# A change to a kernel

A Trainium2 kernel in raw Bass. Each change is traced through the code before it is run; then its result is given, and at the end why.

## The inputs

From the reference program:

~~~python
kernel_name = 'mk_adj_resnorm_d4_adj_r2_0249e4'
~~~

The reference program's inputs, by name, type and shape:

~~~text
x: float32 [8, 1024, 128]
adj: float32 [1024, 1024]
L0_gnn_weight: float32 [128, 128]
L0_gnn_bias: float32 [128]
L1_gnn_q: float32 [128, 128]
L1_gnn_k: float32 [128, 128]
L1_gnn_v: float32 [128, 128]
L2_gnn_g_w: float32 [257]
L2_gnn_g_b: float32 []
L2_gnn_weight: float32 [128, 128]
L2_gnn_bias: float32 [128]
L3_gnn_weight: float32 [3, 1, 128, 128]
L3_gnn_bias: float32 [1, 1, 128]
~~~

## The kernel

This version passes the check below. Parts that the changes do not touch are left out, as marked.

~~~python
import concourse.bass as bass
from concourse import mybir
from contextlib import ExitStack
import numpy as np
F32 = mybir.dt.float32
F16 = mybir.dt.float16
U32 = mybir.dt.uint32
ALU = mybir.AluOpType
ACT = mybir.ActivationFunctionType
AX = mybir.AxisListType
B, N, D = 8, 1024, 128
P = 128
C = N // P
HALF = 512
# ... lines 15 to 37 left out
V_CHUNKS = 5
# ... lines 39 to 41 left out
class Count:
# ... lines 43 to 52 left out
    def end(self):
        assert self.n == self.per, (self.n, self.per)
# ... lines 55 to 57 left out
def adj_resnorm(nc, x, adj, adj_t, w_first, w2, w3, rows, out):
    ctx = ExitStack()
    with ctx:
# ... lines 61 to 66 left out
        adjT = sb("adjT", [P, C, N])
        a_hi = sb("a_hi", [P, C, N], F16)
        a_lo = sb("a_lo", [P, C, N], F16)
        d_hi = sb("d_hi", [P, N], F16)
        d_lo = sb("d_lo", [P, N], F16)
        ident = sb("ident", [P, P])
        ident_up = sb("ident_up", [P, P], F16)
        ones = sb("ones", [P, P])
        w2_sb = sb("w2_sb", [P, D])
        w0s, ms, vs, w2s = (sb(n_, [P, 2, D], F16) for n_ in ("w0s", "ms", "vs", "w2s"))
        w3s = sb("w3s", [P, 3, 2, D], F16)
# ... lines 78 to 84 left out
        deg, dis, dis2, root_deg, eps_deg, r_scale, q_scale = (sb(n_, [P, C]) for n_ in ("deg", "dis", "dis2", "root_deg", "eps_deg", "r_scale", "q_scale"))
# ... lines 86 to 88 left out
        x0s = sb("x0s", [P, 2, C, D], F16)
        yT = sb("yT", [P, 2, N], F16)
        x1T = sb("x1T", [P, 2, N], F16)
        xts = (x1T, sb("x1Tb", [P, 2, N], F16))
        gs = (sb("g", [P, 2, N], F16), sb("gb_", [P, 2, N], F16))
        rs = sb("rs", [P, 2, N], F16)
        vhis = (sb("vhi", [P, C, AVW], F16), sb("vhib", [P, C, AVW], F16))
        vhss = (sb("vhs", [P, C, AVW], F16), sb("vhsb", [P, C, AVW], F16))
        vlos = (sb("vlo", [P, C, D], F16), sb("vlob", [P, C, D], F16))
        att = sb("att", [P, RING, N])
        p_hi, p_lo = sb("p_hi", [P, RING, N], F16), sb("p_lo", [P, RING, N], F16)
        xas = (sb("xa", [P, C, D]), sb("xb1", [P, C, D]))
        qT, kT, w0_sb, v_sb, m_sb = (xas[1][:, j] for j in range(5))
        x2s = sb("x2s", [P, 2, C, D], F16)
        one_sj = sb("one_sj", [P, C, 3], F16)
# ... lines 104 to 111 left out
        xq = sb("xq", [P, 2, N], F16)
        pq = sb("pq", [P, C, D])
        u = sb("u", [P, C, D])
        outb = sb("outb", [P, C, D])
        stats = sb("stats", [P, 5, C, 2, 3])
        pair = sb("pair", [P, C, 2])
        minus_half = sb("minus_half", [P, C])
        small = sb("small", [P, 5, 8, C])
        rsum, rinv = sb("rsum", [P, 9]), sb("rinv", [P, C])
        junk = att[:].rearrange("p r n -> p (r n)").bitcast(F16)
        row_bufs = [t[:].rearrange("p c d -> p (c d)") for t in (pq, u, tmp)]
        row_bufs.append(x2s[:].rearrange("p a c d -> p (a c d)").bitcast(F32))
        r0 = ps("r0", [P, N])
        r1 = ps("r1", [P, N])
        av = ps("av", [P, 3, HALF])
        m7 = ps("m7", [P, HALF])
        r2 = av[:].rearrange("p a n -> p (a n)")[:, 0:N]
        def cd(ap):
            return ap.rearrange("p (c d) -> p c d", c=C)
        z_all = Stage(x3, xq, rs, pq, u, outb, r0)
        z_end = Stage(cd(att[:, 0]), x1T, p_hi[:, 0:2], cd(att[:, 1]), cd(att[:, 2]), cd(att[:, 3]), r1)
        names = ("w_in bc_in wq_in iu_ok x_in x1_in ident_ok const_ok m_cp w3_c m_mm w_max w_sum w_red w_ok wj_c "
                 "dg_mm dg_hi dg_lo adj_hi adj_lo adj_up deg_ok sc_ok b3_ok "
                 "norm_sq norm_r dis_ok x_max x_sum x_st x_hi x_lo "
                 "y0_mm y0_hi y0_lo p0_mm e0_c e0 x1t_mm x1t_hi x1t_lo g_mm g_hi g_lo v_mm v_hi v_s v_lo "
                 "s_mm th ex pm ph pl av_mm e1a e1a_c x2_hi sj_c e1b "
                 "xx_mm xb_c xb_ok y2_mm y2_hi y2_lo rr_mm p2_mm l2_c x3t_mm x3t_hi x3t_lo "
                 "r_mm r_hi r_lo p_mm p_cp u_mm u_ok t_mm q_ok q_hi q_lo o_mm fa f_c stored").split()
        names += [f"ln{k_}{end}" for k_ in range(4) for end in ("", "_r", "_v", "_a")]
        S = {n_: sem(n_) for n_ in names}
# ... lines 142 to 144 left out
        def half(h):
            return slice(h * HALF, (h + 1) * HALF)
# ... lines 147 to 149 left out
            return slice(h * C // 2, (h + 1) * C // 2)
        def is_first(i, n):
            return isinstance(i, int) and i == n
        def x0_of(b):
            return outb if b == 1 else x0
# ... lines 155 to 161 stand in the diff
        def _(sp):
            sp.dma_start(x0[:], x[0]).then_inc(S["x_in"], 16)
            for c in range(C):
                sp.dma_start(adjT[:, c, :], adj_t[chunk(c)]).then_inc(adj_in[c], 16)
                if c == 0:
                    sp.dma_start(xas[1][:, 0:4], w_first).then_inc(S["wq_in"], 16)
            sp.dma_start(x0_of(1)[:], x[1]).then_inc(S["x1_in"], 16)
            sp.dma_start(bias[:], rows.partition_broadcast(P)).then_inc(S["bc_in"], 16)
            for c in range(C):
                if c == len(row_bufs):
                    sp.dma_start(w2_sb[:], w2).then_inc(S["w_in"], 16)
                    sp.dma_start(w3_sb, w3).then_inc(S["w_in"], 16)
                if c >= len(row_bufs):
                    sp.wait_ge(S["deg_ok"], c - len(row_bufs) + 1)
                sp.dma_start(row_bufs[c % len(row_bufs)], adj[chunk(c)]).then_inc(row_in[c], 16)
# ... lines 177 to 187 left out
            for h, (first, end) in enumerate(END_PARTS):
                sp.wait_ge(S["ln3_v"], h + 1)
                sp.wait_ge(S["ln3_a"], B + h)
                sp.dma_start(out_v[B - 1][:, first:end], z_end.outb[:, first:end]).then_inc(S["stored"], 16)
            sp.wait_ge(S["stored"], 16 * (B + 1))
        @block.gpsimd
        def _(pool):
# ... lines 195 to 202 left out
            def norm_root(k_, b):
                pool.wait_ge(S[f"ln{k_}"], LN_LINKS[k_] * b + LN_ARG[k_])
                inverse_root(small[:, k_, ROOT], small[:, k_, ARG]).then_inc(S[f"ln{k_}_r"], 1)
            def row_root(b):
                pool.wait_ge(S["e0_c"], row_links(b + 1))
# ... lines 208 to 217 stand in the diff
                if i >= 2:
                    norm_root(3, i - 2)
                norm_root(1, i)
                row_root(i + 1)
                norm_root(0, i + 1)
# ... lines 223 to 225 left out
            norm_root(2, B - 2)
            norm_root(3, B - 3)
            norm_root(2, B - 1)
            norm_root(3, B - 2)
            for h, part in enumerate(END_PARTS):
                hc = slice(*part)
# ... lines 232 to 235 left out
        def _(act):
            def copy(dst, src, scale=1.0, **more):
                return nc.scalar.activation(dst, src, ACT.Copy, scale=scale, **more)
            def x0_hi(b):
                act.wait_ge(S["x_st"], 5 * (b + 1))
                copy(x0s[:, 0], x0_of(b)[:], xinv[:]).then_inc(S["x_hi"], 1)
            for c in range(C):
                act.wait_ge(adj_in[c], 16)
                if c < C - 1:
                    copy(a_hi[:, c], adjT[:, c], ADJ_UP).then_inc(S["adj_hi"], 1)
                else:
                    for h in range(2):
                        copy(a_hi[:, c, half(h)], adjT[:, c, half(h)], ADJ_UP).then_inc(S["adj_hi"], 1)
                if c == 0:
                    x0_hi(0)
                if c == 1:
                    act.wait_ge(S["m_mm"], 1)
                    copy(m_sb, m7[:, 2 * P:3 * P]).then_inc(S["m_cp"], 1)
            def scale_adj(first, last_):
                for c in range(first, last_):
                    act.wait_ge(S["adj_lo"], c + 1 if c < C - 1 else C + 1)
                    copy(adjT[:, c], adjT[:, c], LO_UP * P_UP).then_inc(S["adj_up"], 1)
            def degrees(first, last_):
                for c in range(first, last_):
                    act.wait_ge(row_in[c], 16)
                    copy(junk[:, c * N:(c + 1) * N], row_bufs[c % len(row_bufs)], accum_out=deg[:, c:c + 1]).then_inc(S["deg_ok"], 1)
            def bias_rows():
                act.wait_ge(S["bc_in"], 16)
                act.wait_ge(S["sc_ok"], 1)
                for c in range(C):
                    l_ = copy(b3_rows[:, c], b3_bc[:], root_deg[:, c:c + 1])
                l_.then_inc(S["b3_ok"], 1)
            def norm(k_, b, t, first, end=C):
                act.wait_ge(S[f"ln{k_}"], LN_LINKS[k_] * (b + 1))
                for j in range(first, end):
                    l_ = nc.scalar.activation(t[:, j], t[:, j], ACT.Identity, scale=small[:, k_, ROOT, j:j + 1],
                                              bias=small[:, k_, SHIFT, j:j + 1])
                if end == C:
                    l_.then_inc(S[f"ln{k_}_a"], 1)
            def copy_x2(b):
                act.wait_ge(S["ln1_v"], b + 1)
                act.wait_ge(S["ln1_a"], b + 1)
                if not is_first(b, 0):
                    act.wait_ge(S["y2_mm"], 2 * b)
                copy(x2s[:, 0], xas[b % 2][:], X_UP).then_inc(S["x2_hi"], 1)
            def y2_hi(b, h):
                act.wait_ge(S["y2_mm"], 2 * b + h + 1)
                copy(yT[:, 0, half(h)], y2_src(b, h), Y2_DOWN).then_inc(S["y2_hi"], 1)
            def x3t_hi(z, b, h):
                act.wait_ge(S["x3t_mm"], 2 * b + h + 1)
                copy(z.xq[:, 0, half(h)], z.acc[:, half(h)], X_UP).then_inc(S["x3t_hi"], 1)
            def r_hi(z, b, h):
                act.wait_ge(S["r_mm"], 2 * b + h + 1)
                for j in range(h * C // 2, (h + 1) * C // 2):
                    l_ = copy(z.gr[:, 0, chunk(j)], r2[:, chunk(j)], r_scale[:, j:j + 1])
                l_.then_inc(S["r_hi"], 1)
            def p_copy(z, b):
                act.wait_ge(S["p_mm"], b + 1)
                copy(z.pq[:], cd(z.acc[:]), R_DOWN * Q_DOWN).then_inc(S["p_cp"], 1)
            def q_hi(z, b, h):
# ... lines 296 to 298 left out
                for j in range(h * C // 2, (h + 1) * C // 2):
                    l_ = copy(z.xq[:, 0, chunk(j)], z.pq[:, j], q_scale[:, j:j + 1])
                l_.then_inc(S["q_hi"], 1)
            def y0_hi(b, h, src):
                act.wait_ge(S["y0_mm"], 2 * b + h + 1)
                copy(yT[:, 0, half(h)], src, Y0_DOWN).then_inc(S["y0_hi"], 1)
            def x1t_hi(b, src):
                for h in range(2):
                    act.wait_ge(S["x1t_mm"], 2 * b + h + 1)
                    copy(xts[b % 2][:, 0, half(h)], src[:, half(h)], X_UP).then_inc(S["x1t_hi"], 1)
            def g_hi(b, src):
                for h in range(2):
                    act.wait_ge(S["g_mm"], 2 * b + h + 1)
                    copy(gs[b % 2][:, 0, half(h)], src[:, half(h)], W_DOWN).then_inc(S["g_hi"], 1)
            def v_hi(b, src):
                for h in range(2):
                    act.wait_ge(S["v_mm"], 2 * b + h + 1)
                    copy(vhis[b % 2][:, half_chunks(h), 0:D], cd(src[:])[:, half_chunks(h)], W_DOWN).then_inc(S["v_hi"], 1)
            def v_scaled(b):
                act.wait_ge(S["v_hi"], 2 * (b + 1))
                copy(vhss[b % 2][:, :, 0:D], vhis[b % 2][:, :, 0:D], 1.0 / LO_UP).then_inc(S["v_s"], 1)
            def exponent(i, t):
# ... lines 321 to 324 left out
                dst = (r1, r0)[(t + (i == 0)) % 2]
                nc.scalar.activation(att[:, s], dst[:], ACT.Tanh, scale=c_tanh).then_inc(S["th"], 1)
                act.wait_ge(S["th"], t8 + t + 1)
                nc.scalar.activation(att[:, s], att[:, s], ACT.Exp, scale=TANH_CAP).then_inc(S["ex"], 1)
            def p_hi_part(i, t):
# ... lines 330 to 333 left out
                copy(p_hi[:, s], att[:, s], 1.0 / LO_UP).then_inc(S["ph"], 1)
            def row_squares(b, h):
                act.wait_ge(S["e0_c"], row_links(b) + 2 + h)
                for j in range(h * C // 2, (h + 1) * C // 2):
                    l_ = nc.scalar.activation(tmp[:, j], xas[b % 2][:, j], ACT.Square, accum_out=small[:, 4, 0, j:j + 1])
                l_.then_inc(S["norm_sq"], 1)
            def start():
                scale_adj(0, 3)
                y0_hi(0, 0, r1[:, half(0)])
                y0_hi(0, 1, r1[:, half(1)])
                degrees(0, 3)
                x0_hi(1)
                for h in range(2):
                    act.wait_ge(S["dg_mm"], h + 1)
                    copy(d_hi[:, half(h)], r0[:, half(h)], 1.0 / ADJ_UP).then_inc(S["dg_hi"], 1)
                scale_adj(3, C)
                degrees(3, 6)
                act.wait_ge(S["p0_mm"], 2)
                y0_hi(1, 0, m7[:])
                norm(0, 0, xas[0], V_CHUNKS)
                x1t_hi(0, r1)
                degrees(6, 7)
                g_hi(0, r2)
                y0_hi(1, 1, av[:, 2])
# ... lines 358 to 376 stand in the diff
                        norm(1, 0, xas[0], V_CHUNKS)
                        copy_x2(0)
# ... lines 379 to 384 stand in the diff
                    if t >= 1:
                        p_hi_part(i, t - 1)
                    if t == 5 and i < B - 1:
                        act.wait_ge(S["p0_mm"], 2 * (i + 1))
                        y2_hi(i - 1, 0)
# ... lines 390 to 400 stand in the diff
                if last:
                    norm(3, i - 2, outb, 0, C // 2)
                    act.wait_ge(S["o_mm"], 2 * (i - 1))
                for h in range(2):
                    x3t_hi(z_all, i - 1, h)
                y0_hi(i + 1, 1, r1[:, half(1)])
                r_hi(z_all, i - 1, 0)
                if last:
# ... lines 409 to 413 left out
                norm(1, i, xas[i % 2], V_CHUNKS)
                q_hi(z_all, i - 1, 0)
                if last:
                    norm(3, i - 2, outb, C // 2)
                copy_x2(i)
                q_hi(z_all, i - 1, 1)
                norm(0, i + 1, xas[(i + 1) % 2], V_CHUNKS)
                x1t_hi(i + 1, r1)
                g_hi(i + 1, r2)
                v_hi(i + 1, r1)
                v_scaled(i + 1)
# ... lines 425 to 430 left out
            xa = xas[(B - 1) % 2]
# ... lines 432 to 437 left out
            def last_x2(h):
                act.wait_ge(S["ln1_v"], B + h)
                act.wait_ge(S["ln1_a"], B + h)
                copy(x2s[:, 0, half_chunks(h)], xa[:, half_chunks(h)], X_UP).then_inc(S["x2_hi"], 1)
            y2_hi(B - 2, 0)
            last_norm(0)
            y2_hi(B - 2, 1)
# ... lines 445 to 447 left out
            norm(2, B - 2, x3, V_CHUNKS)
            act.wait_ge(S["p2_mm"], B - 1)
            for h in range(2):
                y2_hi(B - 1, h)
# ... lines 452 to 458 left out
            norm(3, B - 3, outb, 0)
            norm(2, B - 1, z_end.x3, V_CHUNKS)
# ... lines 461 to 469 left out
            norm(3, B - 2, outb, 0)
            for h, (first, end) in enumerate(END_PARTS):
                act.wait_ge(S["ln3"], LN_LINKS[3] * (B - 1) + 2 * LN_ARG[3] + 1 + h)
                for j in range((first + end) // 2, end):
# ... lines 474 to 477 left out
        def _(dve):
# ... lines 479 to 489 left out
            def ln_arg(k_, b, cs=slice(0, C), at=None, before=0):
# ... lines 491 to 511 left out
                ch.end()
# ... lines 513 to 520 left out
            def ln_norm(k_, b, t):
                dve.wait_ge(S[f"ln{k_}"], LN_LINKS[k_] * (b + 1))
                sm = small[:, k_]
                for j in range(V_CHUNKS):
# ... lines 525 to 528 left out
            nc.vector.memset(x1T[:, 0, half(0)], 1.0)
            nc.vector.memset(vhis[0][:, :, D:D + 1], 1.0)
            nc.vector.memset(vhss[0][:, :, D:D + 1], 1.0 / LO_UP).then_inc(S["const_ok"], 1)
            def x0_max(b):
                if b == 1:
                    dve.wait_ge(S["x1_in"], 16)
                else:
                    dve.wait_ge(S["x_in"], 16 * max(b, 1))
                nc.vector.tensor_reduce(xmax[:], x0_of(b)[:].rearrange("p c d -> p (c d)"), AX.X, ALU.max,
                                        apply_absolute_value=True).then_inc(S["x_max"], 1)
            def x0_scale_read(b):
                dve.wait_ge(S["x_sum"], b + 1)
                ts(xpow[:], m7[:, 4:5], MIN_MAX, None, ALU.max).then_inc(S["x_st"], 1)
            def x0_scales(b):
                ch = Count(dve, S["x_st"], b, 5)
                ch.n = 1
                ch.wait()
                ch.link(ts(xpow[:].bitcast(U32), xpow[:].bitcast(U32), POW2_MASK, None, ALU.bitwise_and))
                ch.link(nc.vector.reciprocal(xinv[:], xpow[:]))
                ch.mark(ts(c_y0[:], xpow[:], 1.0 / SUM_UP, None, ALU.mult))
                ch.mark(ts(xinv[:], xinv[:], SUM_UP, None, ALU.mult))
                ch.end()
            def x0_lo(b):
                dve.wait_ge(S["x_hi"], b + 1)
                stt(x0s[:, 1], x0_of(b)[:], xinv[:], x0s[:, 0], ALU.mult, ALU.subtract).then_inc(S["x_lo"], 1)
            dve.wait_ge(S["ident_ok"], 3)
            ts(ident_up[:], ident[:], ADJ_UP, None, ALU.mult).then_inc(S["iu_ok"], 1)
            x0_max(0)
            x0_scale_read(0)
            x0_scales(0)
            w_ch = Count(dve, S["w_red"], 0, 20)
# ... lines 560 to 567 left out
            def third_layer_weights():
# ... lines 569 to 574 left out
                ch.end()
            def later_max():
                weights_max(3, (w2_sb[:], w3c.rearrange("p k d -> p (k d)")))
            def weights_scale(part, cs):
                n_ = cs.stop - cs.start
                dve.wait_ge(S["w_sum"], part + 1)
                w_ch.link(ts(wpow[:, cs], m7[:, 3 * P:3 * P + n_], MIN_MAX, None, ALU.max))
                w_ch.link(ts(wpow[:, cs].bitcast(U32), wpow[:, cs].bitcast(U32), POW2_MASK, None, ALU.bitwise_and))
                w_ch.link(nc.vector.reciprocal(winv[:, cs], wpow[:, cs]))
                w_ch.link(ts(winv[:, cs], winv[:, cs], SUM_UP, None, ALU.mult))
# ... lines 585 to 592 left out
            def weights_split(*which):
                parts = ((w0_sb, w0s[:, 0], w0s[:, 1]), (m_sb, ms[:, 0], ms[:, 1]),
                         (v_sb, vs[:, 0], vs[:, 1]), (w2_sb[:], w2s[:, 0], w2s[:, 1]),
                         (w3c, w3s[:, :, 0], w3s[:, :, 1]))
                for j in which:
# ... lines 598 to 613 stand in the diff
                parts = [slice(0, N)] if c < C - 1 else [half(0), half(1)]
                for n_, part in enumerate(parts):
                    dve.wait_ge(S["adj_hi"], c + 1 + n_)
                    stt(a_lo[:, c, part], adjT[:, c, part], ADJ_UP, a_hi[:, c, part], ALU.mult,
                        ALU.subtract).then_inc(S["adj_lo"], 1)
                if c == 0:
                    x0_lo(0)
                if c == 2:
                    first_max()
                if c == 4:
                    weights_scale(0, slice(0, 3))
                    first_coefs()
                    weights_split(0)
            def row_scales():
                dve.wait_ge(S["dis_ok"], 1)
                tt(dis2[:], dis[:], dis[:], ALU.mult)
                stt(r_scale[:], dis[:], -R_DOWN, dis[:], ALU.mult, ALU.mult)
                stt(q_scale[:], dis[:], -1.0, dis[:], ALU.mult, ALU.mult)
                ts(eps_deg[:], deg[:], EPS, None, ALU.mult)
                nc.vector.memset(vhis[1][:, :, D:D + 1], 1.0)
                nc.vector.memset(vhss[1][:, :, D:D + 1], 1.0 / LO_UP)
                tt(root_deg[:], deg[:], dis[:], ALU.mult).then_inc(S["sc_ok"], 1)
# ... lines 636 to 638 left out
            def y2_lo(b, h):
                split_lo(yT[:, 1, half(h)], y2_src(b, h), Y2_DOWN, yT[:, 0, half(h)], "y2", 2 * b + h + 1)
# ... lines 641 to 643 left out
            def sums(b):
# ... lines 645 to 649 left out
                ch.end()
# ... lines 651 to 655 left out
            def l2_rank_one(ch, z, b):
                ch.wait()
                for j in range(C):
                    l_ = stt(z.x3[:, j], tmp[:, 0], sig[:, j:j + 1], xas[b % 2][:, j], ALU.mult, ALU.add)
# ... lines 660 to 663 left out
            def l2_end(ch, z, b):
                dve.wait_ge(S["p2_mm"], b + 1)
                ch.link(stt(z.x3[:], cd(z.acc[:]), c_l2, z.x3[:], ALU.mult, ALU.add))
                ch.end()
            def x3t_lo(z, b, h):
                split_lo(z.xq[:, 1, half(h)], z.acc[:, half(h)], X_UP, z.xq[:, 0, half(h)], "x3t", 2 * b + h + 1)
# ... lines 670 to 675 left out
            def u_part(z, b):
                dve.wait_ge(S["u_mm"], b + 1)
                if is_first(b, 0):
# ... lines 679 to 692 left out
            def end_sum(b, h):
                hc = half_chunks(h)
                dve.wait_ge(S["o_mm"], 2 * b + h + 1)
                stt(u[:, hc], cd(r0[:])[:, hc], c_o, u[:, hc], ALU.mult, ALU.add).then_inc(S["fa"], 1)
            def row_sums(b):
# ... lines 698 to 704 left out
                ch.end()
            def attention_residual(b, j):
                o = (j % 3) * AVW
                xa = xas[b % 2]
# ... lines 709 to 711 left out
            def sj_step(ch, b, step, low=True):
                if step == 0:
                    dve.wait_ge(S["ln1_a"], b + 1 + is_first(b, B - 1))
                    dve.wait_ge(S["ln1_v"], b + 1 + is_first(b, B - 1))
                    ch.link(tt(tmp[:], xas[b % 2][:], row(wj_bc[:]), ALU.mult))
# ... lines 717 to 719 left out
                if step == 2:
                    ch.link(tt(tmp[:], xas[b % 2][:], row(wi_bc[:]), ALU.mult))
                    if low:
                        sj_low()
                if step == 3:
                    ch.link(nc.vector.tensor_reduce(sig[:], tmp[:], AX.X, ALU.add))
                    ch.link(ts(sig[:], sig[:], wr_gb[:, 1:2], None, ALU.add))
                    ch.end()
            def x2_lo(b):
                dve.wait_ge(S["x2_hi"], b + 1)
                stt(x2s[:, 1], xas[b % 2][:], X_UP, x2s[:, 0], ALU.mult, ALU.subtract).then_inc(S["e1b"], 1)
# ... lines 731 to 738 left out
            def y0_lo(b, h, src):
                split_lo(yT[:, 1, half(h)], src, Y0_DOWN, yT[:, 0, half(h)], "y0", 2 * b + h + 1)
            def x1t_lo(b, src):
                for h in range(2):
                    split_lo(xts[b % 2][:, 1, half(h)], src[:, half(h)], X_UP, xts[b % 2][:, 0, half(h)], "x1t", 2 * b + h + 1)
            def g_lo(b, src):
                for h in range(2):
                    split_lo(gs[b % 2][:, 1, half(h)], src[:, half(h)], W_DOWN, gs[b % 2][:, 0, half(h)], "g", 2 * b + h + 1)
# ... lines 747 to 750 left out
            class Rows:
                def __init__(self, b):
                    self.b, self.xa = b, xas[b % 2]
# ... lines 754 to 770 left out
                def arg(self):
# ... lines 772 to 779 left out
                    ch.end()
# ... lines 781 to 786 left out
            def start():
                rows = Rows(0)
                rows.begin()
                x0_max(1)
                y0_lo(0, 0, r1[:, half(0)])
                y0_lo(0, 1, r1[:, half(1)])
                dve.wait_ge(S["bc_in"], 16)
                rows.y_half(0, r1[:])
                x0_scale_read(1)
                x0_scales(1)
# ... lines 797 to 800 left out
                x0_lo(1)
                for h in range(2):
                    split_lo(d_lo[:, half(h)], r0[:, half(h)], 1.0 / ADJ_UP, d_hi[:, half(h)], "dg", h + 1)
                third_layer_weights()
                rows.residual()
                ln_begin(0, 0, xas[0])
                weights_split(1, 2)
                later_max()
                ln_shift(0, 0)
# ... lines 810 to 818 stand in the diff
                rows.y_half(1, r2)
                dve.wait_ge(S["adj_up"], C)
# ... lines 821 to 835 stand in the diff
                        ln_begin(0, 1, xas[1])
# ... lines 837 to 860 stand in the diff
                p_lo_part(1, 2)
# ... lines 862 to 875 stand in the diff
                mask(1, 7)
                p_lo_part(1, 6)
                p_lo_part(1, 7)
                y2_lo(0, 0)
                sj_step(sj_ch, 0, 2, False)
# ... lines 881 to 892 stand in the diff
                if i > 2:
                    dve.wait_ge(S["stored"], 16 * (i - 2))
                stt(outb[:], u[:], 0.0, x3[:], ALU.max, ALU.add).then_inc(S["f_c"], 1)
            def front(i):
                nxt = i < B - 1
                l2_ch = Count(dve, S["l2_c"], i - 1, L2_LINKS)
                sums_read(i - 1, m7)
                if nxt:
                    x0_scale_read(i + 1)
                sums(i - 1)
                mask(i, 0)
                l2_read(l2_ch, i - 1, m7)
                if nxt:
                    x0_scales(i + 1)
                for t in range(1, C):
# ... lines 908 to 914 left out
                    if t == 5 and nxt:
                        y2_lo(i - 1, 0)
                p_lo_part(i, C - 1)
                if nxt:
                    x0_lo(i + 1)
                return l2_ch
            def back(i, l2_ch):
# ... lines 922 to 929 stand in the diff
                l2_end(l2_ch, z_all, i - 1)
                ln_begin(2, i - 1, x3)
                if last:
                    ln_arg(3, i - 2)
                row_sums(i)
# ... lines 935 to 938 left out
                y0_lo(i + 1, 0, r1[:, half(0)])
                if last:
# ... lines 941 to 951 left out
                y0_lo(i + 1, 1, r1[:, half(1)])
# ... lines 953 to 971 left out
                x1t_lo(i + 1, r1)
                sj_step(sj_ch, i, 2)
                end_sum(i - 1, 0)
                g_lo(i + 1, r2)
                v_lo(i + 1, r1)
                if i + 2 < B:
                    x0_max(i + 2)
# ... lines 979 to 984 left out
            xa = xas[(B - 1) % 2]
# ... lines 986 to 1006 left out
            y2_lo(B - 2, 0)
            last_norm(0)
            last_norm(1)
            y2_lo(B - 2, 1)
            last_x2_lo(0)
            last_x2_lo(1)
            l2_ch = Count(dve, S["l2_c"], B - 2, L2_LINKS)
# ... lines 1014 to 1024 left out
            y2_lo(B - 1, 0)
            y2_lo(B - 1, 1)
# ... lines 1027 to 1030 left out
            l2_ch = Count(dve, S["l2_c"], B - 1, L2_LINKS)
# ... lines 1032 to 1068 left out
            def end_part(h, first, end):
                hc = slice(first, end)
# ... lines 1071 to 1075 left out
                chunk_stats(END, z.outb, range(first, end)).then_inc(S["ln3"], 1)
                ln_arg(3, B - 1, hc, END, LN_ARG[3] * h)
            def end_norm(h, first, end):
                dve.wait_ge(S["ln3_r"], B + h)
                sm = small[:, END, :, first:end]
# ... lines 1081 to 1083 left out
                for j in range(first, (first + end) // 2):
# ... lines 1085 to 1087 left out
            for h, part in enumerate(END_PARTS):
                end_part(h, *part)
# ... lines 1090 to 1092 left out
        def _(pe):
# ... lines 1094 to 1101 left out
            mm(m7[:, 4:5], ones[:], xmax[:], start=True, stop=True).then_inc(S["x_sum"], 1)
# ... lines 1103 to 1105 left out
            mm(m7[:, 2 * P:3 * P], qT, kT, start=True, stop=True).then_inc(S["m_mm"], 1)
# ... lines 1107 to 1129 left out
            def laplacian_part(dst, src, h, first, end):
                for j in range(h * C // 2, (h + 1) * C // 2):
                    for m in range(first, end):
# ... lines 1133 to 1135 left out
            def adj_x0(h, first=0, last_=C, dst=r1, at=None, loops=True):
                own = [m for m in range(C) if m // (C // 2) == h]
                order = own + [m for m in range(C) if m not in own]
                base = h * HALF
                for n_ in range(first, last_):
                    m = order[n_]
                    if m in own and loops:
                        ends = (base, m * P, (m + 1) * P, base + HALF)
                        pieces = [(a, e) for a, e in zip(ends, ends[1:]) if a < e]
                        for x_part, hi, lo in ((0, a_hi, d_hi), (0, a_lo, d_lo), (1, a_hi, d_hi)):
                            for a, e in pieces:
                                src = lo[:, a:e] if a == m * P else hi[:, m, a:e]
                                l_ = mm(dst[:, a:e], x0s[:, x_part, m], src, start=(n_ == 0 and x_part == 0 and hi is a_hi and a == base),
                                        stop=False, skip_group_check=True)
                        continue
                    l_ = split_product(dst[:, half(h if at is None else at)], x0s[:, 0, m], x0s[:, 1, m], a_hi[:, m, half(h)],
                                       a_lo[:, m, half(h)], n_ == 0, n_ == C - 1)
                    if m in own:
                        for part in range(2):
                            mm(dst[:, chunk(m if at is None else m % (C // 2))], x0s[:, part, m], ident_up[:], start=False, stop=False,
                               skip_group_check=True)
                if last_ == C:
                    l_.then_inc(S["y0_mm"], 1)
            def loop_blocks():
                for h in range(2):
                    for m in range(h * C // 2, (h + 1) * C // 2):
                        dst = r0[:, chunk(m)]
# ... lines 1163 to 1166 left out
            def adj_x2_part(b, part, dst=None):
                h, m0 = part // 4, 2 * (part % 4)
                if part == 4 and dst is None:
                    pe.wait_ge(S["y2_lo"], 2 * b + 1)
                dst = m7[:] if dst is None else dst[:, half(h)]
                for m in range(m0, m0 + 2):
                    l_ = split_product(dst, x2s[:, 0, m], x2s[:, 1, m], a_hi[:, m, half(h)], a_lo[:, m, half(h)],
                                       m == 0, m == C - 1)
                if part % 4 == 3:
                    l_.then_inc(S["y2_mm"], 1)
# ... lines 1177 to 1186 left out
            def weights_sum(part, first, end):
                pe.wait_ge(S["w_max"], end)
                mm(m7[:, 3 * P:3 * P + end - first], ones[:], wmax[:, first:end], start=True, stop=True).then_inc(S["w_sum"], 1)
            pe.wait_ge(S["x_lo"], 1)
            for c in range(C):
                if c == 3:
                    weights_sum(0, 0, 3)
                for h in range(2):
                    if h == 0 or c == C - 1:
                        pe.wait_ge(S["adj_lo"], c + h + 1)
                    l_ = split_product(r1[:, half(h)], x0s[:, 0, c], x0s[:, 1, c], a_hi[:, c, half(h)], a_lo[:, c, half(h)],
                                       c == 0, c == C - 1)
                    if c // (C // 2) == h:
                        for part in range(2):
                            l_ = mm(r1[:, chunk(c)], x0s[:, part, c], ident_up[:], start=False, stop=False, skip_group_check=True)
                    if c == C - 1:
                        l_.then_inc(S["y0_mm"], 1)
# ... lines 1204 to 1206 left out
            def row_max_sum(b):
                pe.wait_ge(S["x_max"], b + 1)
                mm(m7[:, 4:5], ones[:], xmax[:], start=True, stop=True).then_inc(S["x_sum"], 1)
            def x1_t(b, dst):
                pe.wait_ge(S["ln0_v"], b + 1)
                transpose_half(dst, xas[b % 2], 0).then_inc(S["x1t_mm"], 1)
                pe.wait_ge(S["ln0_a"], b + 1)
                transpose_half(dst, xas[b % 2], 1).then_inc(S["x1t_mm"], 1)
            def g_product(b, dst):
                xt = xts[b % 2]
                for h in range(2):
                    pe.wait_ge(S["x1t_lo"], 2 * b + h + 1)
                    split_product(dst[:, half(h)], ms[:, 0], ms[:, 1], xt[:, 0, half(h)], xt[:, 1, half(h)],
# ... lines 1220 to 1223 left out
            def scores(i, t):
                xt, g = xts[i % 2], gs[i % 2]
                dst = (r1, r0)[(t + (i == 0)) % 2]
                for h in range(2):
                    l_ = split_product(dst[:, half(h)], xt[:, 0, chunk(t)], xt[:, 1, chunk(t)],
                                       g[:, 0, half(h)], g[:, 1, half(h)], True, True)
                l_.then_inc(S["s_mm"], 1)
            def next_scores(i, t):
                pe.wait_ge(S["th"], i * C + t - 1)
                scores(i, t)
            def attend(i, t):
                vhi, vlo, vhs = vhis[i % 2], vlos[i % 2], vhss[i % 2]
                pe.wait_ge(S["pl"], i * C + t + 1)
                s = t % RING
                for j in range(C):
                    o = (j % 3) * AVW
                    acc = av[:, j // 3, o:o + D + 1]
                    mm(acc, p_hi[:, s, chunk(j)], vhi[:, t, 0:D + 1], start=(t == 0 and j % 3 == 0), stop=False,
                       skip_group_check=True)
                    mm(acc[:, 0:D], p_hi[:, s, chunk(j)], vlo[:, t, :], start=False, stop=False, skip_group_check=True)
                    l_ = mm(acc, p_lo[:, s, chunk(j)], vhs[:, t, 0:D + 1], start=False, stop=(t == C - 1),
                            skip_group_check=True)
                l_.then_inc(S["av_mm"], 1)
            def start():
                pe.wait_ge(S["w_red"], 6)
                layer0_half(0, 0, r1)
                row_max_sum(1)
# ... lines 1251 to 1253 left out
                pe.wait_ge(S["x_lo"], 2)
                adj_x0(0, 0, C, m7, 0, False)
                adj_x0(1, 0, 4, av[:, 2], 0, False)
                x1_t(0, r1)
                adj_x0(1, 4, 6, av[:, 2], 0, False)
                pe.wait_ge(S["w_red"], 10)
                g_product(0, r2)
                adj_x0(1, 6, C, av[:, 2], 0, False)
                v_product(0, r1)
                pe.wait_ge(S["g_lo"], 2)
                scores(0, 0)
                layer0_half(1, 0, r2)
                layer0_half(1, 1, r2)
                weights_sum(1, 3, 5)
                pe.wait_ge(S["v_lo"], 2)
                scores(0, 1)
                next_scores(0, 2)
                next_scores(0, 3)
                pe.wait_ge(S["e0_c"], 8 + 3)
                attend(0, 0)
# ... lines 1274 to 1319 stand in the diff
                    if part == 0:
                        pe.wait_ge(S["l2_c"], L2_LINKS * (i - 1) + 1)
                    adj_x2_part(i - 1, part)
                pe.wait_ge(S["v_lo"], 2 * (i + 1))
                scores(i, 0)
                pe.wait_ge(S["fa"], 2 * (i - 1))
                scores(i, 1)
                if nxt:
                    pe.wait_ge(S["y2_lo"], 2 * (i - 1))
                    row_max_sum(i + 1)
                pe.wait_ge(S["e1b"], i)
                pe.wait_ge(S["y2_lo"], 2 * (i - 1))
                sum_x2(m7)
                next_scores(i, 2)
                if nxt:
                    pe.wait_ge(S["x_st"], 5 * (i + 1) + 1)
                sums_w2(m7, i - 1)
                next_scores(i, 3)
# ... lines 1338 to 1340 left out
                attend(i, 0)
                next_scores(i, 4)
                attend(i, 1)
                adj_x2(2)
                next_scores(i, 5)
                attend(i, 2)
                if nxt:
                    adj_x2(3)
                next_scores(i, 6)
                attend(i, 3)
                next_scores(i, 7)
                attend(i, 4)
                if nxt:
                    adj_x2(4)
                    attend(i, 5)
                    for part in range(5, 8):
                        adj_x2(part)
                    attend(i, 6)
                    attend(i, 7)
                else:
                    attend(i, 5)
                    attend(i, 6)
                    attend(i, 7)
                    adj_x2(3)
                    pe.wait_ge(S["th"], (i + 1) * C)
# ... lines 1366 to 1376 stand in the diff
                transpose_half(r0, x3, 0).then_inc(S["x3t_mm"], 1)
                pe.wait_ge(S["ln2_a"], i)
                transpose_half(r0, x3, 1).then_inc(S["x3t_mm"], 1)
                adj_x0(1, C - 3)
                pe.wait_ge(S["e1a"], i + 1)
# ... lines 1382 to 1384 left out
                project(r0, xq, w3s[:, 1, 0], w3s[:, 1, 1]).then_inc(S["p_mm"], 1)
# ... lines 1386 to 1389 left out
                laplacian_part(r0, rs, 0, 0, C // 2)
                pe.wait_ge(S["r_lo"], 2 * i)
                project_half(r2, xq, w3s[:, 2, 0], w3s[:, 2, 1], 1).then_inc(S["u_mm"], 1)
                laplacian_part(r0, rs, 0, C // 2, C).then_inc(S["t_mm"], 1)
                apply_laplacian(r0, rs, C // 2, C).then_inc(S["t_mm"], 1)
                pe.wait_ge(S["q_lo"], 2 * i - 1)
                laplacian_part(r0, xq, 0, 0, C // 2)
                pe.wait_ge(S["q_ok"], 2 * i)
                laplacian_part(r0, xq, 1, 0, C // 2)
                x1_t(i + 1, r1)
                pe.wait_ge(S["q_lo"], 2 * i)
                laplacian_part(r0, xq, 0, C // 2, C).then_inc(S["o_mm"], 1)
# ... lines 1402 to 1404 left out
                laplacian_part(r0, xq, 1, C // 2, C).then_inc(S["o_mm"], 1)
# ... lines 1406 to 1427 left out
            pe.wait_ge(S["y2_lo"], 2 * (B - 1))
            pe.wait_ge(S["th"], C * B)
            project(r0, yT, w2s[:, 0], w2s[:, 1]).then_inc(S["p2_mm"], 1)
            for first in (0, 2):
                pe.wait_ge(S["e1b"], B + first // 2)
                for part in (first, first + 1, first + 4, first + 5):
                    adj_x2_part(B - 1, part, r1)
# ... lines 1435 to 1438 left out
            pe.wait_ge(S["y2_lo"], 2 * B)
# ... lines 1440 to 1445 left out
            apply_laplacian(r0, rs, 0, C // 2).then_inc(S["t_mm"], 1)
            apply_laplacian(r0, rs, C // 2, C - 1)
            x3_t(z_end, B - 1)
            apply_laplacian(r0, rs, C - 1, C).then_inc(S["t_mm"], 1)
# ... lines 1450 to 1457 left out
            for h in range(2):
                apply_laplacian(r0, xq, h * C // 2, (h + 1) * C // 2).then_inc(S["o_mm"], 1)
            pe.wait_ge(S["q_lo"], 2 * B)
            for h, (first, end) in enumerate(END_PARTS):
                if h == 1:
                    pe.wait_ge(S["u_ok"], B)
                apply_laplacian((r1, r2)[h], z_end.xq, first, end).then_inc(S["o_mm"], 1)
def kernel(**inputs):
# ... lines 1466 to 1487 left out
    args.append(nc.dram_tensor("out_0", (B, N, D), _mybir.dt.float32, kind="ExternalOutput").ap())
# ... lines 1489 to 1491 left out
~~~

## The check

Each version is built for the chip and then run in the instruction-level simulator with its race detector on. The run must end, and the outputs must be finite and agree with the reference within bounds. A version can fail by a data race, a semaphore race, a deadlock, NaN or inf, wrong values, a read of memory that it has not written, or a refusal by the build. The simulator fills memory that was never written with NaN and refuses most reads of bytes that still belong to an earlier tile.

## Change 1, to the kernel above

~~~diff
--- before.py
+++ after.py
@@ -155,7 +155,7 @@
         def y2_src(b, h):
             if is_first(b, B - 1):
                 return r1[:, half(h)]
-            return r0[:, half(1)] if is_first(b, B - 2) and h == 1 else m7[:]
+            return r0[:, half(1)] if b in (0, B - 2) and h == 1 else m7[:]
         def row_links(b):
             return 8 * min(b, 2) + 4 * max(b - 2, 0)
         @block.sync
@@ -208,10 +208,10 @@
                 inverse_root(small[:, 4, ROOT], small[:, 4, ARG]).then_inc(S["norm_r"], 1)
             row_root(0)
             norm_root(0, 0)
+            row_root(1)
+            norm_root(0, 1)
             pool.wait_ge(S["deg_ok"], C)
             inverse_root(dis[:], deg[:]).then_inc(S["dis_ok"], 1)
-            row_root(1)
-            norm_root(0, 1)
             norm_root(1, 0)
             for i in range(1, B - 1):
                 norm_root(2, i - 1)
@@ -358,19 +358,22 @@
                 v_hi(0, r1)
                 for t in range(C):
                     exponent(0, t)
-                    if t == 0:
-                        v_scaled(0)
-                        degrees(7, 8)
+                    if t == C - 1:
+                        norm(0, 1, xas[1], V_CHUNKS)
                     if t >= 1:
                         p_hi_part(0, t - 1)
-                norm(0, 1, xas[1], V_CHUNKS)
+                    if t == 1:
+                        v_scaled(0)
+                    if t == 5:
+                        degrees(7, 8)
+                x1t_hi(1, r0)
                 p_hi_part(0, C - 1)
-                x1t_hi(1, r0)
                 g_hi(1, r1)
                 v_hi(1, r0)
-                v_scaled(1)
                 for t in range(C):
                     exponent(1, t)
+                    if t == 0:
+                        v_scaled(1)
                     if t >= 1:
                         p_hi_part(1, t - 1)
                     if t == 3:
@@ -379,6 +382,7 @@
                 p_hi_part(1, C - 1)
                 act.wait_ge(S["p0_mm"], 4)
                 y2_hi(0, 0)
+                x0_hi(2)
             def front(i):
                 for t in range(C):
                     exponent(i, t)
@@ -390,11 +394,12 @@
                 p_hi_part(i, C - 1)
             def back(i):
                 last = i >= 2
+                if last:
+                    act.wait_ge(S["y0_mm"], 2 * (i + 1))
+                    x0_hi(i + 1)
+                y2_hi(i - 1, 1)
                 if not last:
                     bias_rows()
-                act.wait_ge(S["y0_mm"], 2 * (i + 1))
-                x0_hi(i + 1)
-                y2_hi(i - 1, 1)
                 act.wait_ge(S["p2_mm"], i)
                 y0_hi(i + 1, 0, r1[:, half(0)])
                 norm(2, i - 1, x3, V_CHUNKS)
@@ -598,16 +603,19 @@
                     w, hi, lo = parts[j]
                     w_ch.link(ts(hi, w, winv[:, j:j + 1], None, ALU.mult))
                     w_ch.mark(stt(lo, w, winv[:, j:j + 1], hi, ALU.mult, ALU.subtract))
-            def gate_weights():
+            def gate_range():
                 ch = Count(dve, S["wj_c"], 0, 6)
                 ch.link(nc.vector.tensor_reduce(wjp[:, 0:1], wj_bc[:], AX.X, ALU.add, apply_absolute_value=True))
                 ch.link(ts(wjp[:, 1:2], wjp[:, 0:1], MIN_MAX, None, ALU.max))
                 ch.link(ts(wjp[:, 1:2].bitcast(U32), wjp[:, 1:2].bitcast(U32), POW2_MASK, None, ALU.bitwise_and))
                 ts(wjp[:, 3:4], wjp[:, 1:2], 1.0 / (X_UP * SJ_UP), None, ALU.mult)
                 ch.link(nc.vector.reciprocal(wjp[:, 2:3], wjp[:, 1:2]))
+                return ch
+            def gate_weights(ch):
                 ch.link(ts(wjp[:, 2:3], wjp[:, 2:3], SJ_UP, None, ALU.mult))
                 ch.link(ts(wj_bc[:], wj_bc[:], wjp[:, 2:3], None, ALU.mult))
                 ch.end()
+            def l2_coef():
                 w_ch.link(ts(c_l2, wpow[:, 3:4], 1.0 / (X_UP * SUM_UP * ADJ_UP * Y2_DOWN), None, ALU.mult))
                 w_ch.mark(ts(c_l2, c_l2, wr_gb[:, 0:1], None, ALU.mult))
             for c in range(C):
@@ -810,9 +818,11 @@
                 ln_norm(0, 0, xas[0])
                 y0_lo(1, 0, m7[:])
                 x1t_lo(0, r1)
+                wj_ch = gate_range()
                 g_lo(0, r2)
                 y0_lo(1, 1, av[:, 2])
                 v_lo(0, r1)
+                gate_weights(wj_ch)
                 rows = Rows(1)
                 rows.begin()
                 rows.y_half(0, r2)
@@ -821,15 +831,16 @@
                 mask(0, 0)
                 weights_scale(1, slice(3, 5))
                 second_coefs()
+                l2_coef()
                 for t in range(1, C):
                     mask(0, t)
+                    if t == C - 1:
+                        x1t_lo(1, r0)
                     p_lo_part(0, t - 1)
                     if t == 1:
                         rows.stats_half(0)
                         rows.stats_half(1)
                         rows.arg()
-                    if t == 2:
-                        row_scales()
                     if t == 3:
                         rows.residual()
                     if t == 4:
@@ -837,24 +848,24 @@
                     if t == 5:
                         ln_shift(0, 1)
                         ln_norm(0, 1, xas[1])
-                    if t == 6:
-                        gate_weights()
+                g_lo(1, r1)
                 p_lo_part(0, C - 1)
-                x1t_lo(1, r0)
-                g_lo(1, r1)
-                x0_max(2)
+                row_scales()
                 v_lo(1, r0)
                 row_sums(0)
                 for j in range(C):
                     l_ = attention_residual(0, j)
                 l_.then_inc(S["e1a"], 1)
                 mask(1, 0)
+                x0_max(2)
                 mask(1, 1)
                 p_lo_part(1, 0)
                 dve.wait_ge(S["e1a"], 1)
                 ln_begin(1, 0, xas[0])
                 mask(1, 2)
+                x0_scale_read(2)
                 p_lo_part(1, 1)
+                x0_scales(2)
                 ln_shift(1, 0)
                 ln_norm(1, 0, xas[0])
                 mask(1, 3)
@@ -862,14 +873,13 @@
                 x2_lo(0)
                 mask(1, 4)
                 p_lo_part(1, 3)
-                x0_scale_read(2)
-                x0_scales(2)
                 sj_ch = Count(dve, S["sj_c"], 0, 5)
                 for k_ in range(2):
                     sj_step(sj_ch, 0, k_)
                 mask(1, 5)
                 p_lo_part(1, 4)
-                weights_split(3)
+                weights_split(3, 4)
+                w_ch.end()
                 mask(1, 6)
                 p_lo_part(1, 5)
                 sj_low()
@@ -881,12 +891,11 @@
                 l2_ch = Count(dve, S["l2_c"], 0, L2_LINKS)
                 sums_read(0, m7)
                 sums(0)
-                weights_split(4)
-                w_ch.end()
+                x0_lo(2)
                 sj_step(sj_ch, 0, 3)
                 l2_read(l2_ch, 0, m7)
+                y2_lo(0, 1)
                 l2_rank_one(l2_ch, z_all, 0)
-                x0_lo(2)
                 return l2_ch
             def relu_residual(i):
                 dve.wait_ge(S["fa"], 2 * (i - 1))
@@ -922,8 +931,8 @@
                 last = i >= 2
                 xa, xn = xas[i % 2], xas[(i + 1) % 2]
                 sj_ch = Count(dve, S["sj_c"], i, 5)
-                y2_lo(i - 1, 1)
                 if last:
+                    y2_lo(i - 1, 1)
                     dve.wait_ge(S["f_c"], i - 1)
                     ln_stats(3, i - 2, outb)
                 l2_row(l2_ch, z_all)
@@ -1274,46 +1283,48 @@
                 for t in range(4, C):
                     next_scores(0, t)
                     attend(0, t - 3)
-                attend(0, 5)
                 pe.wait_ge(S["th"], C - 1)
                 x1_t(1, r0)
-                attend(0, 6)
+                attend(0, 5)
                 pe.wait_ge(S["th"], C)
                 g_product(1, r1)
-                attend(0, 7)
+                attend(0, 6)
                 v_product(1, r0)
                 pe.wait_ge(S["g_lo"], 4)
                 scores(1, 0)
+                attend(0, 7)
                 pe.wait_ge(S["v_lo"], 4)
                 scores(1, 1)
                 next_scores(1, 2)
                 next_scores(1, 3)
+                row_max_sum(2)
                 pe.wait_ge(S["e1a"], 1)
                 attend(1, 0)
                 next_scores(1, 4)
-                row_max_sum(2)
                 attend(1, 1)
                 next_scores(1, 5)
                 attend(1, 2)
+                next_scores(1, 6)
                 pe.wait_ge(S["x_st"], 11)
                 pe.wait_ge(S["e1b"], 1)
                 adj_x2_part(0, 0)
-                next_scores(1, 6)
                 attend(1, 3)
+                next_scores(1, 7)
                 adj_x2_part(0, 1)
-                next_scores(1, 7)
                 attend(1, 4)
                 adj_x2_part(0, 2)
                 attend(1, 5)
                 adj_x2_part(0, 3)
+                pe.wait_ge(S["th"], 2 * C)
+                adj_x2_part(0, 4, r0)
+                adj_x2_part(0, 5, r0)
                 attend(1, 6)
-                attend(1, 7)
+                adj_x2_part(0, 6, r0)
                 pe.wait_ge(S["y2_lo"], 1)
                 sum_x2(m7)
+                attend(1, 7)
                 sums_w2(m7, 0)
-                pe.wait_ge(S["l2_c"], 1)
-                for part in range(4, 8):
-                    adj_x2_part(0, part)
+                adj_x2_part(0, 7, r0)
             def front(i):
                 nxt = i < B - 1
                 def adj_x2(part):
@@ -1366,11 +1377,15 @@
                     for part in range(4, 8):
                         adj_x2_part(i - 1, part, r0)
             def back(i):
+                ahead = 2 * is_first(i, 1)
+                if ahead:
+                    pe.wait_ge(S["x_lo"], i + 2)
+                    adj_x0(0, 0, ahead)
                 pe.wait_ge(S["y2_lo"], 2 * i)
                 pe.wait_ge(S["th"], (i + 1) * C)
                 project(r0, yT, w2s[:, 0], w2s[:, 1]).then_inc(S["p2_mm"], 1)
                 pe.wait_ge(S["x_lo"], i + 2)
-                adj_x0(0)
+                adj_x0(0, ahead)
                 adj_x0(1, 0, C - 3)
                 layer0_half(i + 1, 0, r1)
                 pe.wait_ge(S["ln2_v"], i)
~~~

### Trace

1. Hunks in order.
- `y2_src`: (b=0, h=1) moves from m7 to r0 half 1.
- Pool: `row_root(1)` and `norm_root(0, 1)` go ahead of the `deg_ok` wait and `dis_ok`.
- ACT start: `norm(0,1)` at t=7; `v_scaled(0)` from t=0 to t=1, after `p_hi_part(0, 0)`; `degrees(7, 8)` from t=0 to t=5; `x1t_hi(1)` earlier; `v_scaled(1)` after `exponent(1, 0)`. Touches, among others, vhs, att (through junk), deg and x1Tb.
- ACT: `x0_hi(2)` at the end of start; `back` is reordered.
- DVE: gate weights are split in three; `l2_coef` is earlier; `row_scales`, `x1t_lo(1)`, `g_lo(1)`, `x0_max(2)`, `x0_scales(2)`, `weights_split(3, 4)`, `x0_lo(2)` and `y2_lo(0, 1)` move.
- PE: attends are interleaved with `x1_t`, `g_product`, `v_product` and `adj_x2_part`; `row_max_sum(2)` is earlier; parts 4 to 7 go to r0; `back(1)` does two `adj_x0` blocks ahead.

2. The r0 move. `adj_x2_part(0, 4, r0)` gives h=1, so it writes `r0[:, half(1)]`. `scores(1, t)` uses `(r1, r0)[t % 2]`, so r0's last user is t=7. `pe.wait_ge(S["th"], 2 * C)` waits for 16, which is the tanh of (1, 7). The read of r0 is over by then. `y2_hi(0, 1)` waits y2_mm ≥ 2 and reads the same half. `project(r0, ...)` waits y2_lo ≥ 2, so it overwrites r0 only after both halves are read. This closes.

3. Can th = 16 be reached? ACT runs `exponent(1, 7)` after `p_hi_part(1, 5)`, while PE has already issued `attend(1, 5)` and `next_scores(1, 7)`. The printed lines show no cycle.

4. m7. `row_max_sum(2)` waits x_max ≥ 3, from `x0_max(2)`. DVE issues that after `weights_scale(1, ...)` and `y0_lo(1, 0, m7[:])`, two of the earlier m7 readers. The next overwrite, `adj_x2_part(0, 0)`, waits x_st ≥ 11: ten from batches 0 and 1, plus the increment of `x0_scale_read(2)`. `sum_x2(m7)` waits y2_lo ≥ 1. This closes.

5. `x0_hi(2)` lost its y0_mm ≥ 4 wait. ACT has already run `y0_hi(1, 1, av[:, 2])`, whose wait is `2 * b + h + 1` = 4, so PE's reads of x0s for batch 1 are finished. x_st ≥ 15 is reached by `x0_scales(2)`. `x0_lo(2)` waits x_hi ≥ 3. In `back`, `adj_x0(0, 0, 2)` waits x_lo ≥ 3, and `adj_x0(0, 2)` continues at n_=2, so `start` is given once. r1 was last read by the tanh of (1, 6), covered by th ≥ 16. This closes.

6. Pool and degrees. `row_root(1)` needs e0_c from Rows(1), which does not use dis. `dis_ok` needs deg_ok 8, from ACT at t=5 of batch 0. `row_scales()` now comes after `p_lo_part(0, C - 1)`. No cycle appears. Its memsets of vhis[1] and vhss[1] column D precede `mask(1, 0)` on DVE, and its final op signals only sc_ok; the later pl increments follow on DVE.

7. Where does `degrees(7, 8)` write? Its copy has destination `junk[:, c * N:(c + 1) * N]`, with junk = att seen as F16. For c=7 that is elements 7168 to 8191, bytes 14336 to 16383 of a partition. One att slot is 1024 × 4 = 4096 bytes, so slot 3 is bytes 12288 to 16383. The write covers the upper half of `att[:, 3]`. z_end uses `att[:, 3]`, so RING is at least 4 and t=3 sits in slot 3.

8. Before the change this ran at t=0, after `exponent(0, 0)`, when slot 3 held no score yet. At t=5 slot 3 has held the exponentials of (0, 3). Who still reads them? ACT's `p_hi_part(0, 3)` ran at t=4, and ACT's own wait for th ≥ 6 in `exponent(0, 5)` covers it. DVE issues `mask(0, 4)` and then `p_lo_part(0, 3)`, the low split, which takes the residue of att slot 3 against p_hi; its body is left out, but att is the only fp32 source of the probabilities.

9. Is `p_lo_part(0, 3)` ordered before the junk write? ACT at t=5 runs `exponent(0, 5)`, `p_hi_part(0, 4)`, `degrees(7, 8)`. `degrees` waits only on row_in[7]. Reusing slot 1 (RING 4) for `exponent(0, 5)` needs pl 2, and `p_hi_part(0, 4)` needs `mask(0, 4)`, which precedes `p_lo_part(0, 3)` on DVE. PE gives no more: `next_scores(0, 5)` follows `attend(0, 1)`, hence pl ≥ 2, not 4. The waits inside `exponent` and `p_hi_part` are left out; their buffers need nothing stronger. So after mask (0, 4), DVE's read of slot 3 and ACT's path to the junk write run side by side. This suspicion stays open as a write-after-read race on `att[:, 3]`.

10. `v_scaled(0)`. It writes `vhss[0][:, :, 0:D]`, read by `attend(0, 0)` as `vhs[:, t, 0:D + 1]`. `attend` is printed whole and waits only `S["pl"]` ≥ 1; PE waits e0_c ≥ 11 before it. Neither names v_s. Before the change, `v_scaled(0)` preceded `p_hi_part(0, 0)` on ACT, so ph, then pl, carried the order. Now ACT does `exponent(0, 1)`, `p_hi_part(0, 0)`, `v_scaled(0)`, so ph 1 and pl 1 can be raised before the scaled copy is done.

11. Does another wait cover it? `next_scores(0, 3)` waits th ≥ 2, the tanh of (0, 1), issued before `v_scaled(0)`. e0_c 11 is the third link of Rows(1) (8 + 3). It is no later ACT signal on the printed lines. Only an unseen wait on v_s or on an increment of a later ACT instruction, for instance inside `p_lo_part`, could order the pair. `v_scaled(1)` does close: it stands before `p_hi_part(1, 0)`, so pl ≥ 9 covers it.

12. The rest. `gate_range` and `gate_weights` keep six links on wj_c. `l2_coef` follows `second_coefs`, after `weights_scale(1, ...)` has written wpow[:, 3:4]. w_ch keeps its total of 20, with `w_ch.end()` moved behind the last split. `x1_t(1, r0)` waits th ≥ 7, where slot t=6 was r1's partner: for i=0 the destination is `(r1, r0)[(t + 1) % 2]`, so t=6 uses r0 and its tanh is the seventh. `g_product(1, r1)` waits th ≥ 8. Both close.

13. Weighing. Two moved ACT instructions lost order that only their old place gave. `v_scaled(0)` against `attend(0, 0)` is met first, though an unseen v_s wait could cover it. `degrees(7, 8)` into att slot 3 against `p_lo_part(0, 3)` comes later in the same batch and has no ordering on the printed lines. Both are unordered accesses to one SBUF range, so the forecast is a data race reported by the detector, ahead of any wrong value.

Verdict before the run: it fails with a data race (chance of passing: 12 in 100).

### Result

The version failed with a data race.

~~~text
RaceCondition: Single-core race (core 0)
READ(vhs) without proper synchronization with prior op WRITE(vhs) which is Activation instruction #48, but this READ is only synchronized with Activation instructions through #47.
Prior Instruction I-301 : ACT Activation wait:S[v_hi]>=2 out=[dt.float16@vhs_set:[[1040, 128], [130, 8], [1, 128]]] in=[dt.float16@vhi_set:[[1040, 128], [130, 8], [1, 128]], 0, 0.00048828125, 0] func=ActivationFunctionType.Copy  update:S[v_s]++1
Current Instruction I-4184 :  PE Matmult out=[dt.float32@av_set:[[1536, 128], [1, 129]]] in=[dt.float16@vhs_set:[[1040, 128], [1, 129]], dt.float16@p_lo_set:[[4096, 128], [1, 128]]] start_tensor_calc=False stop_tensor_calc=False tile_size=(128, 128) tile_position=(0, 0) 
~~~

## Trying a fix

Step 10 found it: I-301 is `v_scaled(0)`, Activation #48, while I-4184 in `attend(0, 0)` is synchronized only through #47. The copy is put ahead of `p_hi_part(0, 0)`, whose ph and pl chain PE already awaits. Step 9's `degrees(7, 8)` slip gets mended too.

~~~diff
--- before.py
+++ after.py
@@ -361,9 +361,9 @@
                     if t == C - 1:
                         norm(0, 1, xas[1], V_CHUNKS)
+                    if t == 1:
+                        v_scaled(0)
                     if t >= 1:
                         p_hi_part(0, t - 1)
                     if t == 1:
-                        v_scaled(0)
-                    if t == 5:
                         degrees(7, 8)
                 x1t_hi(1, r0)
~~~

With `v_scaled(0)` ahead of `p_hi_part(0, 0)`, pl 1 follows the vhs write. `degrees(7, 8)` at t=1 writes the upper half of `att[:, 3]` before `exponent(0, 3)`, and the th wait in `exponent(0, 2)` lies between them. No semaphore count changes. The new position adds no visible cycle, since row 7 needs only deg_ok 4. What remains is a hidden fault in the other moves, such as `row_scales()` just before `row_sums(0)`, whose body is left out. Chance of passing: 77 in 100.

The patched version passed the check.

The run confirms that the patched version passes; it was not run on a chip. It cures the vhs fault by restoring the order that pl carries. The patch gives up most of the delay of `degrees(7, 8)`, now at t=1 instead of t=5, and puts `v_scaled(0)` ahead of `p_hi_part(0, 0)`. The link from ph to pl rests on left-out bodies. `row_scales()` is not directly before `row_sums(0)`, as the text before the run has it: `v_lo(1, r0)` stands between them. No run tested the `degrees` move alone, so the need for it is not proven.

## Why change 1 failed

In the passing kernel `v_scaled(0)` stood at `if t == 0:`. The wait `pe.wait_ge(S["pl"], i * C + t + 1)` therefore covered it, provided pl follows ph in the left-out bodies.

The deciding rule is the message's: a read must be synchronised with the prior write. A wait reached through a queue covers only what stands ahead of the signalling instruction.

The Trainium skill's architecture overview says engines run in parallel and unsynchronised access to the same memory is a real hazard. A chip could read unwritten columns; whether timing would expose it is not run.

The trace in hindsight. The forecast was right. Steps 10 and 11 decided it. Their doubt about an unseen v_s wait is settled: the message reports no synchronisation that reaches the copy.

Step 3 is false in "PE has already issued `attend(1, 5)`": the printed order puts `attend(1, 5)` after `next_scores(1, 7)`, and nothing on the printed lines makes it precede `exponent(1, 7)`. Its conclusion stands.

Steps 7 to 9 recount correctly: bytes 14336 to 16383, slot 3, and RING 4, which the message's row of 4096 elements for p_lo over N = 1024 bears out. They rested on left-out bodies of `p_lo_part`, `exponent` and `p_hi_part`. That second race was never reported by a run. The patched version does not have it, since the write at t=1 comes before `exponent(0, 3)` fills the slot.

To carry over. When an instruction moves later in its engine's queue, and the reader does not wait on its own semaphore, check whether readers were covered only by a later increment of that queue, and whether the move now puts it behind that increment.
